# A change to a kernel

A Trainium2 kernel in raw Bass. Each change is traced through the code before it is run; then its result is given, and at the end why.

## The inputs

From the reference program:

~~~python
kernel_name = 'mk_adj_resnorm_d4_adj_r2_a3e782'
~~~

The reference program's inputs, by name, type and shape:

~~~text
x: float32 [64, 128, 128]
adj: float32 [128, 128]
L0_gnn_W1: float32 [256, 128]
L0_gnn_b1: float32 [256]
L0_gnn_g1: float32 [256]
L0_gnn_be1: float32 [256]
L0_gnn_W2: float32 [128, 256]
L0_gnn_b2: float32 [128]
L0_gnn_g2: float32 [128]
L0_gnn_be2: float32 [128]
L1_gnn_W1: float32 [128, 128]
L1_gnn_b1: float32 [128]
L1_gnn_W2: float32 [128, 128]
L1_gnn_b2: float32 [128]
L2_gnn_W_lin: float32 [128, 128]
L2_gnn_W_val: float32 [128, 128]
L2_gnn_a: float32 [4, 32]
L2_gnn_W_out: float32 [128, 128]
L2_gnn_src: int32 [256]
L2_gnn_dst: int32 [256]
L3_gnn_Wg0: float32 [128, 128]
L3_gnn_bg0: float32 [128]
L3_gnn_Wg1: float32 [128, 128]
L3_gnn_bg1: float32 [128]
L3_gnn_Wih: float32 [4, 512, 128]
L3_gnn_Whh: float32 [4, 512, 128]
L3_gnn_bih: float32 [4, 512]
L3_gnn_bhh: float32 [4, 512]
~~~

## The kernel

This version passes the check below. Parts that the changes do not touch are left out, as marked.

~~~python
from contextlib import ExitStack
import numpy as np
import concourse.bass as bass
from concourse import mybir
from concourse.alu_op_type import AluOpType as ALU
FP = mybir.dt.float32
ACT = mybir.ActivationFunctionType
AX = mybir.AxisListType
B, N, D = 64, 128, 128
HID = 256
E = 256
HEADS = 4
DH = D // HEADS
SKIPS = 4
TPG = 4
GW = TPG * D
G = B // TPG
NC0 = HID // 128
EPS = 1e-5
SLOPE = 0.2
COLS = ["b1a", "b1b", "g1a", "g1b", "be1a", "be1b", "b2", "g2", "be2", "l1b1", "l1b2", "bg0", "bg1", "att"]
COL = {name: k for k, name in enumerate(COLS)}
BIH = len(COLS)
BHH = BIH + 4 * SKIPS
NCOL = BHH + 4 * SKIPS
MATS = ["w1a", "w1b", "w2a", "w2b", "l1w1", "l1w2", "wlin", "wval", "wout", "wg0", "wg1"]
MAT = {name: k * 128 for k, name in enumerate(MATS)}
PROBES = 15
PASSES = 3
MID = N // 2
ROUNDS = 2
CUT = 16
DEFLATE = 2.0 * np.sqrt(2.0) / (8.0 * 2.0 ** -24)
TINY = 1e-30
FAR = 1e30
FIRST = 8
SECOND = FIRST + 3 * G + 3
TURN = SECOND + 2 * G + 2
assert TURN + G < N - 2
UNIT_B = {1: 4, 2: 8, 3: 8, 4: 16}
GATE_FN = [ACT.Sigmoid, ACT.Sigmoid, ACT.Tanh, ACT.Sigmoid]
def steps(eng, step, lag):
    head = lag + 2 + lag % 2
    for s in range(head):
        step(s, s % 2)
    with eng.Fori(head, G - 1, 2) as s:
        step(s, 0)
        step(s + 1, 1)
    for s in range(G, G + lag):
        step(s, s % 2)
def on(s, lag):
    return not isinstance(s, int) or 0 <= s - lag < G
def since(g, n):
    return not isinstance(g, int) or g >= n
def build(nc, x, adj, adj_t, cols, mats, wih, whh, edges, out, stop=99):
    ctx = ExitStack()
    with ctx:
        def sb(name, *shape, dt=FP):
            return ctx.enter_context(nc.sbuf_tensor(name, [N, *shape], dt))
        def sem(name):
            return ctx.enter_context(nc.semaphore(name))
        bank = [ctx.enter_context(nc.psum_tensor(f"bank{k}", [128, 512], FP)) for k in range(8)]
        X = sb("X", B * D)
        H = sb("H", NC0 * B * N)
        V2 = H[:, 0:B * D]
        HT = H[:, B * D:2 * B * D]
        OT = sb("OT", B * N)
# ... lines 68 to 75 left out
        ident = identw[:, 1:N + 1]
# ... lines 77 to 85 left out
        A = sb("A", N)
        QT = sb("QT", N)
        VB = sb("VB", N)
        VV = [VB, sb("VC", N)]
        WW = sb("WW", N)
        rowb = sb("rowb", N)
        WB = sb("WB", N)
        scr = sb("scr", N)
        scr2 = sb("scr2", N)
        diag = sb("diag", N)
        off = sb("off", N + 1)
# ... lines 97 to 106 left out
        Z = sb("Z", N)
        gam = sb("gam", N)
        sg = sb("sg", 96)
        ZT = sb("ZT", N)
        U = sb("U", N)
        UT = sb("UT", N)
        buf = [[sb(f"buf{k}{h}", GW) for h in range(2)] for k in range(3)]
        feed = [sb(f"feed{h}", GW) for h in range(2)]
        wide = [sb(f"wide{h}", 2 * GW) for h in range(2)]
        st0 = sb("st0", NC0, G, 6)
        st1 = sb("st1", G, 6)
# ... lines 118 to 131 left out
        both = sb("both", E)
# ... lines 133 to 137 left out
        far_b = sb("far_b", E)
        a_blk = sb("a_blk", HEADS)
        le, pr, scf, scb = [OT[:, k * 2 * E:(k + 1) * 2 * E].rearrange("p (c e) -> p c e", c=2) for k in range(4)]
        logit, attn = [OT[:, k * 2 * E:(k + 1) * 2 * E].rearrange("p (c e) -> p c e", c=2) for k in (4, 5)]
        bsum = sb("bsum", 4 * SKIPS)
        gate = [OT[:, h * 4 * GW:(h + 1) * 4 * GW].rearrange("p (g c) -> p g c", g=4) for h in range(2)]
        cell = [OT[:, (8 + h) * GW:(9 + h) * GW] for h in range(2)]
        tcel = [OT[:, (10 + h) * GW:(11 + h) * GW] for h in range(2)]
        hprev = [OT[:, (12 + h) * GW:(13 + h) * GW] for h in range(2)]
        fc = [OT[:, (14 + h) * GW:(15 + h) * GW] for h in range(2)]
        s_adj, s_x, s_store = sem("adj_in"), sem("x_in"), sem("stored")
        s_mat, s_w = sem("matrices_in"), sem("lstm_edges_in")
        s_const = sem("constants_built")
        s_vec = sem("vector_done")
        s_sq, s_sqr = sem("sqrt_asked"), sem("sqrt_done")
        s_pe, s_ask = sem("tensor_done"), sem("tensor_asked")
        s_row, s_rowc = sem("a_updated"), sem("row_copied")
        s_spread = sem("row_spread")
        s_xturn, s_xcol, s_t, s_flag = sem("x_turned"), sem("x_column_ready"), sem("t_ready"), sem("flags_ready")
        s_xrow, s_prow, s_wcol = sem("x_row_ready"), sem("p_row_ready"), sem("p_column_ready")
        s_vcol, s_vq, s_qt = sem("vcol_ready"), sem("v_qt_done"), sem("qt_updated")
        s_act, s_acta = sem("act_done"), sem("act_asked")
        def stage_sems(prefix, names):
            return {n: sem(f"{prefix}_{n}") for n in names.split()}
        a0 = stage_sems("l0a", "agg agg_copied hid hid_copied")
        c0 = stage_sems("l0c", "relu mm copied")
        d0 = stage_sems("l0d", "affine tr added")
        f1 = stage_sems("l1", "normed fed agg agg_copied hid hid_relu val val_copied res added")
        g2 = stage_sems("l2a", "normed fed tr tr_copied proj q_copied v_copied gath gath_copied lrelu logit logit_copied")
        h2 = stage_sems("l2b", "vals weighted agg agg_copied res added")
        k3 = stage_sems("l3a", "normed fed agg agg_copied lin lin_biased lin_relu agg2 agg2_copied lin2 lin2_biased lin2_relu")
        m3 = stage_sems("lstm", "gates gates_read cell tanh_cell h prod")
        o3 = stage_sems("out", "fed tr added normed")
        block = ctx.enter_context(nc.Block())
        def tile(t, g, k):
            return t[:, bass.ds(g * GW + k * D, D)]
        def group(t, g):
            return t[:, bass.ds(g * GW, GW)]
        def m(name):
            return mat[:, MAT[name]:MAT[name] + 128]
        def c(name):
            return col[:, COL[name]:COL[name] + 1]
        def sc(j):
            return sm[:, j:j + 1]
        RS, CS, DG, T0, DEG, DEG1, DC, DC1, POS, POS1, _, _, SQ, SQ1, DI, DI1, NT, NT1 = range(18)
        SIG, NRM2, SGN, LIVE, DEN, NEGC, PCOL, KDOT, VCOL, WCOL, NV, NW, TWOS = range(20, 33)
        NCV1, BETA, XCOL = range(33, 36)
        DEAD = 47
        LO, HI, STEP, LAM, CNT, GAMR, N2, MX, LABS, LMAX, ROWS = range(36, 47)
        LSTM, done = [], 0
        for w in range(1, SKIPS + 1):
            pairs = B // UNIT_B[w] // 2
            LSTM.append((w, UNIT_B[w], pairs, done))
            done += pairs * 2 * w
        def win(w, b0, i):
            n = N // w
            return HT.rearrange("p (b t) -> p b t", t=N)[:, bass.ds(b0, UNIT_B[w]), i:i + (n - 1) * w + 1:w]
        def cut(t, w):
            n = UNIT_B[w] * (N // w)
            return t[:, 0:n].rearrange("p (b v) -> p b v", b=UNIT_B[w])
        @block.sync
        def _(sp):
            sp.dma_start(adj_sb[:, :], adj).then_inc(s_adj, 16)
            sp.dma_start(adjT_sb[:, :], adj_t).then_inc(s_adj, 16)
            sp.dma_start(col[:, :], cols).then_inc(s_mat, 16)
            sp.dma_start(mat[:, :], mats).then_inc(s_mat, 16)
            for k in range(4):
                b0, b1 = k * B // 4, (k + 1) * B // 4
                sp.dma_start(X[:, b0 * D:b1 * D].rearrange("p (b d) -> p b d", d=D),
                             x[b0:b1].rearrange("b n d -> n b d")).then_inc(s_x, 16)
            sp.dma_start(edge_i[:, :], edges).then_inc(s_w, 16)
            sp.dma_start(wih_sb[:, :, :], wih).then_inc(s_w, 16)
# ... lines 210 to 216 left out
        def _(pool):
# ... lines 218 to 222 left out
            gp.affine_select(out=identw[:, :], in_=identw[:, :], compare_op=ALU.not_equal, fill=1.0, base=1,
                             pattern=[[-1, N + 2]], channel_multiplier=1).then_inc(s_const, 1)
            gp.affine_select(out=head_mask[:, :], in_=head_mask[:, :], compare_op=ALU.is_ge, fill=0.0, base=0,
                             pattern=[[-DH, HEADS]], channel_multiplier=1).then_inc(s_const, 1)
            pool.wait_ge(s_const, 5)
# ... lines 228 to 237 left out
            def feeder(src, ready, fed, used):
                def step(s, par):
                    if on(s, 0):
                        g = s
                        if ready is not None:
                            pool.wait_ge(ready, g + 1)
                        if since(g, 2):
                            pool.wait_ge(used, g - 1)
                        gp.tensor_copy(feed[par][:, :], group(src, g)).then_inc(fed, 1)
                steps(pool, step, 0)
            for k in range(N - 2):
                pool.wait_ge(s_sq, k + 2)
                gp.tensor_scalar(lives[:, k + 1:k + 2], sc(SIG), TINY, None, ALU.is_gt)
                gp.tensor_scalar(sc(DEAD), sc(SIG), TINY, FAR, ALU.is_le, ALU.mult).then_inc(s_flag, 1)
            if stop > 0:
                feeder(X, f1["normed"], f1["fed"], f1["agg"])
# ... lines 254 to 262 left out
        CONSTS = 10
        @block.vector
        def _(dve):
# ... lines 266 to 268 left out
            def did(ins):
                n[0] += 1
                ins.then_inc(s_vec, 1)
                return n[0]
            def link(ins):
                dve.wait_ge(s_vec, did(ins))
            def from_pe():
                pes[0] += 1
                dve.wait_ge(s_pe, pes[0])
            def from_sqrt():
                sqs[0] += 1
                dve.wait_ge(s_sqr, sqs[0])
            def from_act():
                acts[0] += 1
                dve.wait_ge(s_act, acts[0])
            def absolute(o, i):
                return v.scalar_tensor_tensor(out=o, in0=i, scalar=-1.0, in1=i, op0=ALU.mult, op1=ALU.max)
            def dot(o, a, b, tmp):
                return v.scalar_tensor_tensor(out=tmp, in0=a, scalar=1.0, in1=b, op0=ALU.mult, op1=ALU.mult,
                                              accum_out=o)
            def axpy(o, a, s, b):
                return v.scalar_tensor_tensor(out=o, in0=a, scalar=s, in1=b, op0=ALU.mult, op1=ALU.add)
            dve.wait_ge(s_adj, 32)
# ... lines 292 to 300 left out
            did(v.tensor_scalar(sm[:, POS:POS + 2], sm[:, DEG:DEG + 2], 0.0, None, ALU.is_gt))
            v.tensor_scalar(sm[:, DC:DC + 2], sm[:, DEG:DEG + 2], TINY, None, ALU.max).then_inc(s_sq, 1)
            from_sqrt()
            link(v.reciprocal(sm[:, DI:DI + 2], sm[:, SQ:SQ + 2]))
# ... lines 305 to 308 left out
            link(v.tensor_tensor(sm[:, DI:DI + 2], sm[:, DI:DI + 2], sm[:, POS:POS + 2], ALU.mult))
            v.tensor_copy(QT[:, :], ident).then_inc(s_ask, 1)
            link(v.tensor_tensor(scr[:, :], adj_sb[:, :], adjT_sb[:, :], ALU.add))
            link(v.tensor_scalar(A[:, :], ident, sc(DEG), None, ALU.mult))
# ... lines 313 to 317 left out
            v.scalar_tensor_tensor(out=A[:, :], in0=A[:, :], scalar=sc(DI), in1=bank[0][:, 0:N],
                                   op0=ALU.mult, op1=ALU.mult).then_inc(s_row, 1)
            def need(count):
                dve.wait_ge(s_vec, count)
            def finish_batch(stats, k, gamma, beta, width):
                for j, st in enumerate(stats):
                    link(v.bn_aggr(bnp[:, 8 + 2 * j:10 + 2 * j], st))
                mv = bnp[:, 8:8 + 2 * width].rearrange("p (j t) -> p j t", t=2)
                v.tensor_scalar(bnp[:, 12:12 + width], mv[:, :, 1], EPS, None, ALU.add).then_inc(s_acta, 1)
                from_act()
                link(v.reciprocal(bnp[:, 12:12 + width], bnp[:, 14:14 + width]))
                link(v.tensor_tensor(bnp[:, k:k + width], gamma, bnp[:, 12:12 + width], ALU.mult))
                link(v.tensor_tensor(bnp[:, 12:12 + width], mv[:, :, 0], bnp[:, k:k + width], ALU.mult))
                v.tensor_tensor(bnp[:, k + width:k + 2 * width], beta, bnp[:, 12:12 + width],
                                ALU.subtract).then_inc(s_acta, 1)
            def l0_first(k):
                if k == FIRST:
                    dve.wait_ge(s_mat, 2 * 16)
                s = k - FIRST - 2
                if 0 <= s < 3 * G and s % 3:
                    g, j = s // 3, s % 3 - 1
                    dve.wait_ge(a0["hid_copied"], 2 * g + j + 1)
                    did(v.bn_stats(st0[:, j, g, :], H[:, g * GW + j * B * N:g * GW + j * B * N + GW]))
                if s == 3 * G - 1:
                    need(n[0])
                    finish_batch([st0[:, j, :, :].rearrange("p g t -> p (g t)") for j in range(NC0)], 0,
                                 col[:, COL["g1a"]:COL["g1a"] + 2], col[:, COL["be1a"]:COL["be1a"] + 2], 2)
                s = k - SECOND - 3
                if 0 <= s < 2 * G and s % 2 == 0:
                    g = s // 2
                    dve.wait_ge(c0["copied"], g + 1)
                    did(v.bn_stats(st1[:, g, :], OT[:, g * GW:(g + 1) * GW]))
                    if g == G - 1:
                        need(n[0])
                        finish_batch([st1[:, :, :].rearrange("p g t -> p (g t)")], 4, c("g2"), c("be2"), 1)
                g = k - TURN - 1
                if 0 <= g < G:
                    dve.wait_ge(d0["tr"], g + 1)
                    v.tensor_tensor(X[:, g * GW:(g + 1) * GW], bank[6 + g % 2][:, :], X[:, g * GW:(g + 1) * GW],
                                    ALU.add).then_inc(d0["added"], 1)
            def l0_second(k):
                g = k - TURN - 1
                if 0 <= g < G:
                    dve.wait_ge(d0["added"], g + 1)
                    for i in range(TPG):
                        v.bn_stats(stx[:, g * TPG + i, :], X[:, (g * TPG + i) * D:(g * TPG + i + 1) * D])
            for t in (VV[0], VV[1], WB):
                zero = did(v.memset(t[:, :], 0.0))
            need(zero)
            from_pe()
            v.tensor_copy(VV[0][:, 1:N], bank[0][:, 1:N]).then_inc(s_xrow, 1)
            dve.wait_ge(s_xrow, 1)
            sig = did(dot(sc(SIG), VV[0][:, 2:N], VV[0][:, 2:N], scr[:, 2:N]))
            need(sig)
            axpy(sc(NRM2), VV[0][:, 1:2], VV[0][:, 1:2], sc(SIG)).then_inc(s_sq, 1)
            for k in range(N - 2):
                J, J1 = slice(k + 1, N), slice(k + 2, N)
                vv, vn = VV[k % 2], VV[(k + 1) % 2]
                a1 = vv[:, k + 1:k + 2]
                need(sig)
                zero = did(v.tensor_scalar(sc(SGN), a1, 0.0, 0.5, ALU.is_ge, ALU.subtract))
                if k:
                    dve.wait_ge(s_row, k + 1)
                    did(v.memset(WB[:, k:k + 1], 0.0))
                    zero = did(v.memset(vn[:, k:k + 2], 0.0))
                l0_first(k)
                need(zero)
                from_sqrt()
                v.tensor_tensor(off[:, k + 1:k + 2], sc(TWOS), sc(SGN), ALU.mult).then_inc(s_t, 1)
                dve.wait_ge(s_t, k + 1)
                v1 = did(v.tensor_tensor(a1, off[:, k + 1:k + 2], a1, ALU.add))
                need(v1)
                den = did(axpy(sc(DEN), a1, a1, sc(SIG)))
                l0_second(k)
                from_pe()
                dve.wait_ge(s_rowc, k + 1)
                axpy(WB[:, J], rowb[:, J], off[:, k + 1:k + 2], bank[1][:, J]).then_inc(s_prow, 1)
                need(den)
                dve.wait_ge(s_flag, k + 1)
                den = did(v.tensor_scalar(sc(DEN), sc(DEN), sc(DEAD), -0.5, ALU.max, ALU.mult))
                dve.wait_ge(s_prow, k + 1)
                kdot = did(dot(sc(KDOT), vv[:, J], WB[:, J], scr[:, J]))
                need(den)
                negc = did(v.reciprocal(sc(NEGC), sc(DEN)))
                need(negc)
                kap = did(v.tensor_tensor(sc(KDOT), sc(KDOT), sc(NEGC), ALU.mult))
                ncv = did(v.tensor_tensor(sc(NCV1), a1, sc(NEGC), ALU.mult))
                beta = did(v.tensor_tensor(sc(BETA), WB[:, k + 1:k + 2], sc(NEGC), ALU.mult))
                dve.wait_ge(s_vcol, k + 1)
                nv = did(v.tensor_tensor(sc(NV), sc(VCOL), sc(NEGC), ALU.mult))
                need(beta)
                beta = did(axpy(sc(BETA), sc(NCV1), sc(KDOT), sc(BETA)))
                if k < N - 3:
                    y = did(axpy(vn[:, J1], WB[:, J1], sc(NCV1), rowb[:, J1]))
                    b1 = vn[:, k + 2:k + 3]
                    need(y)
                    axpy(vn[:, J1], vv[:, J1], sc(BETA), vn[:, J1]).then_inc(s_xrow, 1)
                dve.wait_ge(s_wcol, k + 1)
                nw = did(v.tensor_tensor(sc(NW), bank[2][:, N + 2:N + 3], sc(NEGC), ALU.mult))
                if k < N - 3:
                    dve.wait_ge(s_xrow, k + 2)
                    sig = did(dot(sc(SIG), vn[:, k + 3:N], vn[:, k + 3:N], scr[:, k + 3:N]))
                need(nw)
                nw = did(axpy(sc(NW), sc(NV), sc(KDOT), sc(NW)))
                if k < N - 3:
                    need(sig)
                    axpy(sc(NRM2), b1, b1, sc(SIG)).then_inc(s_sq, 1)
                need(nw)
                upd = did(axpy(A[:, J], vv[:, J], sc(NW), A[:, J]))
                need(upd)
                axpy(A[:, J], WB[:, J], sc(NV), A[:, J]).then_inc(s_row, 1)
                dve.wait_ge(s_vq, k + 1)
                axpy(QT[:, :], bank[2][:, 0:N], sc(NV), QT[:, :]).then_inc(s_qt, 1)
            dve.wait_ge(s_row, N - 1)
            dve.wait_ge(s_qt, N - 2)
            v.tensor_tensor(VB[:, :], A[:, :], ident, ALU.mult)
            v.tensor_tensor(WB[:, :], A[:, :], above, ALU.mult).then_inc(s_ask, 1)
            from_pe()
            link(v.tensor_copy(diag[:, :], bank[0][:, 0:N]))
            link(v.tensor_scalar(lives[:, 1:N - 1], lives[:, 1:N - 1], -2.0, 1.0, ALU.mult, ALU.add))
            link(v.tensor_tensor(off[:, 1:N - 1], off[:, 1:N - 1], lives[:, 1:N - 1], ALU.mult))
            did(v.tensor_copy(off[:, N - 1:N], bank[0][:, 2 * N - 1:2 * N]))
            did(v.memset(off[:, 0:1], 0.0))
            link(v.memset(off[:, N:N + 1], 0.0))
            did(v.tensor_tensor(noff2[:, :], off[:, :], off[:, :], ALU.mult))
            did(absolute(scr[:, :], off[:, 0:N]))
            link(absolute(WB[:, :], off[:, 1:N + 1]))
            did(v.tensor_scalar(noff2[:, :], noff2[:, :], TINY, -1.0, ALU.max, ALU.mult))
            link(v.tensor_tensor(WB[:, :], WB[:, :], scr[:, :], ALU.add))
            did(v.tensor_tensor(VB[:, :], diag[:, :], WB[:, :], ALU.subtract))
            link(v.tensor_tensor(WB[:, :], diag[:, :], WB[:, :], ALU.add))
            did(v.tensor_reduce(sc(LO), VB[:, :], AX.X, ALU.min))
            link(v.tensor_reduce(sc(HI), WB[:, :], AX.X, ALU.max))
            link(v.tensor_tensor(sc(STEP), sc(HI), sc(LO), ALU.subtract))
            link(v.tensor_scalar(sc(STEP), sc(STEP), 1.0 / (N * PROBES + 1), None, ALU.mult))
            sh = shifted.rearrange("p (i w) -> p i w", w=PROBES)
            pv = pivots.rearrange("p (i w) -> p i w", w=PROBES)
            probe, cnt, cnt2 = sg[:, 64:64 + PROBES], sg[:, 80:80 + PROBES], sg[:, 48:48 + PROBES]
            for ps in range(PASSES):
                link(v.tensor_scalar(probe, (grid_idx if ps == 0 else probe_idx)[:, :], sc(STEP), sc(LO),
                                     ALU.mult, ALU.add))
                link(v.tensor_tensor(sh, diag[:, :].unsqueeze(2).to_broadcast([N, N, PROBES]),
                                     probe.unsqueeze(1).to_broadcast([N, N, PROBES]), ALU.subtract))
                dn = did(v.tensor_copy(pv[:, 0, :], sh[:, 0, :]))
                up = did(v.tensor_copy(pv[:, N - 1, :], sh[:, N - 1, :]))
                for i in range(1, MID + 1):
                    b = N - 1 - i
                    dve.wait_ge(s_vec, dn)
                    r_dn = did(v.reciprocal(cnt, pv[:, i - 1, :]))
                    dve.wait_ge(s_vec, up)
                    if b >= MID:
                        r_up = did(v.reciprocal(cnt2, pv[:, b + 1, :]))
                    dve.wait_ge(s_vec, r_dn)
                    dn = did(axpy(pv[:, i, :], cnt, noff2[:, i:i + 1], sh[:, i, :]))
# ... lines 472 to 478 left out
                if ps == 0:
                    link(v.tensor_tensor(sh, cnt.unsqueeze(1).to_broadcast([N, N, PROBES]),
                                         edge_idx[:, 0:N].unsqueeze(2).to_broadcast([N, N, PROBES]), ALU.is_le))
                    v.tensor_reduce(scr[:, :], sh, AX.X, ALU.add).then_inc(s_ask, 1)
                    from_pe()
                    link(axpy(sc(LO), bank[0][:, 0:1], sc(STEP), sc(LO)))
# ... lines 485 to 610 left out
            def finish_norm():
                me, mo, qe, qo = stx[:, :, 1], stx[:, :, 4], stx[:, :, 2], stx[:, :, 5]
                did(v.tensor_tensor(lnt[:, 0, :], me, mo, ALU.subtract))
                did(v.tensor_tensor(mean[:, :], me, mo, ALU.add))
                link(v.tensor_tensor(lnt[:, 1, :], qe, qo, ALU.add))
                did(v.tensor_tensor(lnt[:, 0, :], lnt[:, 0, :], lnt[:, 0, :], ALU.mult))
                did(v.tensor_scalar(mean[:, :], mean[:, :], 0.5, None, ALU.mult))
                link(v.tensor_scalar(lnt[:, 1, :], lnt[:, 1, :], 1.0 / D, EPS, ALU.mult, ALU.add))
                axpy(lnt[:, 2, :], lnt[:, 0, :], 0.25, lnt[:, 1, :]).then_inc(s_acta, 1)
                from_act()
                link(v.reciprocal(rstd[:, :], lnt[:, 3, :]))
            def normalise(g, signal):
                for k in range(TPG):
                    b = g * TPG + k
                    ins = v.tensor_scalar(tile(X, g, k), tile(X, g, k), mean[:, bass.ds(b, 1)],
                                          rstd[:, bass.ds(b, 1)], ALU.subtract, ALU.mult)
                ins.then_inc(signal, 1)
            def add_and_stats(g, src, ready, signal):
                dve.wait_ge(ready, g + 1)
                v.tensor_tensor(group(X, g), src, group(X, g), ALU.add).then_inc(signal, 1)
                dve.wait_ge(signal, g + 1)
                for k in range(TPG):
                    v.bn_stats(stx[:, bass.ds(g * TPG + k, 1), :], tile(X, g, k))
# ... lines 634 to 661 left out
            def step(s, par):
                if on(s, 0):
                    normalise(s, g2["normed"])
                if on(s, 2):
# ... lines 666 to 668 left out
                    if since(g, 2):
                        dve.wait_ge(g2["gath"], g - 1)
                    v.tensor_copy(buf[1][q][:, :], bank[1][:, :]).then_inc(g2["q_copied"], 1)
                if on(s, 3):
                    g = s - 3
                    q = (par - 3) % 2
                    dve.wait_ge(g2["gath_copied"], g + 1)
                    v.scalar_tensor_tensor(out=wide[q][:, :], in0=wide[q][:, :], scalar=SLOPE, in1=wide[q][:, :],
                                           op0=ALU.mult, op1=ALU.max).then_inc(g2["lrelu"], 1)
                if on(s, 4):
                    g = s - 4
# ... lines 680 to 695 left out
            link(v.tensor_tensor(scf[:, :, :], scf[:, :, :], scb[:, :, :], ALU.max))
            v.tensor_tensor(le[:, :, :], le[:, :, :], scf[:, :, :], ALU.subtract).then_inc(s_acta, 1)
            from_act()
            for k in range(2):
# ... lines 700 to 727 left out
            if stop <= 2:
                for g in range(G):
                    normalise(g, o3["normed"])
                return
            def biased(dst, src, bias):
                return v.tensor_tensor(dst.rearrange("p (b d) -> p b d", d=D), src.rearrange("p (b d) -> p b d", d=D),
                                       bias[:, :].unsqueeze(1).to_broadcast([N, TPG, D]), ALU.add)
            def step(s, par):
                if on(s, 0):
                    normalise(s, k3["normed"])
                if on(s, 2):
                    g = s - 2
                    dve.wait_ge(k3["lin"], g + 1)
                    if since(g, 2):
                        dve.wait_ge(k3["agg2"], g - 1)
                    biased(buf[1][par][:, :], bank[1][:, :], B0).then_inc(k3["lin_biased"], 1)
                if on(s, 4):
                    g = s - 4
# ... lines 746 to 773 left out
            def step(s, par):
                if on(s, 0):
                    add_and_stats(s, bank[par][:, :], o3["tr"], o3["added"])
# ... lines 777 to 782 left out
        def _(act):
            a = nc.scalar
            asked = [0]
            def ask():
                asked[0] += 1
                act.wait_ge(s_acta, asked[0])
            act.wait_ge(s_sq, 1)
            a.activation(sm[:, SQ:SQ + 2], sm[:, DC:DC + 2], ACT.Sqrt).then_inc(s_sqr, 1)
            def l0_norm(k):
                if k == SECOND - 2:
                    ask()
                    a.activation(bnp[:, 14:16], bnp[:, 12:14], ACT.Sqrt).then_inc(s_act, 1)
                    ask()
                if k == TURN - 1:
                    ask()
                    a.activation(bnp[:, 14:15], bnp[:, 12:13], ACT.Sqrt).then_inc(s_act, 1)
                    ask()
            def l0(k):
                s = k - FIRST - 1
                if 0 <= s < 3 * G:
                    g, j = s // 3, s % 3 - 1
                    if j < 0:
                        act.wait_ge(a0["agg"], g + 1)
                        if g:
                            act.wait_ge(a0["hid"], 2 * g)
                        a.activation(buf[0][0][:, :], bank[3][:, :], ACT.Copy).then_inc(a0["agg_copied"], 1)
                    else:
                        act.wait_ge(a0["hid"], 2 * g + j + 1)
                        a.activation(H[:, g * GW + j * B * N:g * GW + j * B * N + GW], bank[4 + j][:, :], ACT.Identity,
                                     bias=col[:, COL["b1a"] + j:COL["b1a"] + j + 1]).then_inc(a0["hid_copied"], 1)
                s = k - SECOND + 2
                if 0 <= s < 2 * G:
                    g, j = s // 2, s % 2
                    hj = H[:, g * GW + j * B * N:g * GW + j * B * N + GW]
                    a.activation(hj, hj, ACT.Relu, scale=bnp[:, j:j + 1], bias=bnp[:, 2 + j:3 + j]
                                 ).then_inc(c0["relu"], 1)
                s = k - SECOND - 2
                if 0 <= s < 2 * G and s % 2 == 0:
                    g = s // 2
                    act.wait_ge(c0["mm"], g + 1)
                    a.activation(OT[:, g * GW:(g + 1) * GW], bank[3 + g % 2][:, :], ACT.Identity, bias=c("b2")
                                 ).then_inc(c0["copied"], 1)
                g = k - TURN + 1
                if 0 <= g < G:
                    if g >= 2:
                        act.wait_ge(d0["tr"], g - 1)
                    a.activation(buf[0][g % 2][:, :], OT[:, g * GW:(g + 1) * GW], ACT.Identity, scale=bnp[:, 4:5],
                                 bias=bnp[:, 5:6]).then_inc(d0["affine"], 1)
            for k in range(N - 1):
                if k < N - 2:
                    act.wait_ge(s_xturn, k + 1)
                    a.activation(sc(XCOL), bank[1][:, 0:1], ACT.Copy).then_inc(s_xcol, 1)
                act.wait_ge(s_sq, k + 2)
                a.activation(sc(TWOS), sc(NRM2), ACT.Sqrt, scale=4.0).then_inc(s_sqr, 1)
                if k < N - 2:
                    act.wait_ge(s_spread, k + 1)
                    if k:
                        act.wait_ge(s_row, k + 1)
                    a.activation(rowb[:, k + 1:N], bank[0][:, k + 1:N], ACT.Copy).then_inc(s_rowc, 1)
                    l0_norm(k)
                    act.wait_ge(s_t, k + 1)
                    act.wait_ge(s_xcol, k + 1)
                    if k:
                        act.wait_ge(s_vq, k)
                    a.activation(sc(VCOL), ident[:, k + 1:k + 2], ACT.Identity, scale=off[:, k + 1:k + 2],
                                 bias=sc(XCOL)).then_inc(s_vcol, 1)
                    l0(k)
            ask()
            a.activation(log_adj[:, :], log_adj[:, :], ACT.Ln).then_inc(s_act, 1)
            def norm_sqrt():
                ask()
                a.activation(lnt[:, 3, :], lnt[:, 2, :], ACT.Sqrt).then_inc(s_act, 1)
            norm_sqrt()
            if stop <= 0:
                return
            def step(s, par):
                if on(s, 1):
                    g = s - 1
                    q = (par - 1) % 2
                    act.wait_ge(f1["agg"], g + 1)
                    if since(g, 2):
                        act.wait_ge(f1["hid"], g - 1)
                    a.activation(buf[0][q][:, :], bank[0][:, :], ACT.Copy).then_inc(f1["agg_copied"], 1)
                if on(s, 2):
                    g = s - 2
                    act.wait_ge(f1["hid"], g + 1)
                    if since(g, 2):
                        act.wait_ge(f1["val"], g - 1)
                    a.activation(buf[1][par][:, :], bank[2][:, :], ACT.Relu, bias=c("l1b1")
                                 ).then_inc(f1["hid_relu"], 1)
            steps(act, step, 4)
# ... lines 874 to 876 left out
            def step(s, par):
                if on(s, 1):
# ... lines 879 to 881 left out
                    if since(g, 2):
                        act.wait_ge(g2["proj"], g - 1)
                    a.activation(buf[0][q][:, :], bank[0][:, :], ACT.Copy).then_inc(g2["tr_copied"], 1)
                if on(s, 2):
                    g = s - 2
                    act.wait_ge(g2["proj"], g + 1)
                    a.activation(group(V2, g), bank[2][:, :], ACT.Copy).then_inc(g2["v_copied"], 1)
                if on(s, 3):
                    g = s - 3
# ... lines 891 to 900 left out
            def step(s, par):
                if on(s, 1):
                    g = s - 1
                    q = (par - 1) % 2
                    act.wait_ge(h2["agg"], g + 1)
                    if since(g, 2):
                        act.wait_ge(h2["res"], g - 1)
                    a.activation(buf[0][q][:, :], bank[2][:, :], ACT.Copy).then_inc(h2["agg_copied"], 1)
            steps(act, step, 2)
            norm_sqrt()
            if stop <= 2:
                return
            def step(s, par):
                if on(s, 1):
# ... lines 915 to 917 left out
                    if since(g, 2):
                        act.wait_ge(k3["lin"], g - 1)
                    a.activation(buf[0][q][:, :], bank[0][:, :], ACT.Copy).then_inc(k3["agg_copied"], 1)
                if on(s, 2):
                    g = s - 2
                    act.wait_ge(k3["lin_biased"], g + 1)
                    a.activation(buf[1][par][:, :], buf[1][par][:, :], ACT.Relu).then_inc(k3["lin_relu"], 1)
                if on(s, 3):
                    g = s - 3
                    q = (par - 3) % 2
                    act.wait_ge(k3["agg2"], g + 1)
                    if since(g, 2):
                        act.wait_ge(k3["lin2"], g - 1)
                    a.activation(buf[2][q][:, :], bank[2][:, :], ACT.Copy).then_inc(k3["agg2_copied"], 1)
                if on(s, 4):
                    g = s - 4
# ... lines 934 to 957 left out
        def _(pe):
            t = nc.tensor
            asked = [0]
            def ask():
                asked[0] += 1
                pe.wait_ge(s_ask, asked[0])
            def spread(dst, column, sel):
                return t.matmul(dst, column.to_broadcast([N, N]), sel, start=True, stop=True)
            def turn(dst, src):
                return t.transpose(dst, src, ident)
            def row_to_col(dst, rows):
                return t.transpose(dst, rows[0:1, :], ident[0:1, 0:1])
            def turn_col(dst, column):
                return t.transpose(dst, column.to_broadcast([N, N]), ident)
            ask()
            turn_col(bank[0][:, 0:N], sc(DI))
            turn_col(bank[0][:, N:2 * N], sc(DI1)).then_inc(s_pe, 1)
            def l0(k, half):
                w = slice(half * GW // 2, (half + 1) * GW // 2)
                s = k - FIRST
                if s == 0 and half == 0:
                    pe.wait_ge(s_x, 4 * 16)
                    pe.wait_ge(s_mat, 2 * 16)
                ins = done = None
                if 0 <= s < 3 * G:
                    g, j = s // 3, s % 3 - 1
                    if j < 0:
                        done = a0["agg"]
                        for i in (2 * half, 2 * half + 1):
                            b = g * TPG + i
                            ins = t.matmul(bank[3][:, i * N:(i + 1) * N], X[:, b * D:(b + 1) * D], AhT[:, :],
                                           start=True, stop=True)
                    else:
                        if half == 0:
                            pe.wait_ge(a0["agg_copied"], g + 1)
                            if g:
                                pe.wait_ge(a0["hid_copied"], 2 * g - 1 + j)
                        done = a0["hid"]
                        ins = t.matmul(bank[4 + j][:, w], mat[:, j * 128:(j + 1) * 128], buf[0][0][:, w],
                                       start=True, stop=True)
                s = k - SECOND
                if 0 <= s < 2 * G:
                    g, w = s // 2, slice(s % 2 * GW // 2, (s % 2 + 1) * GW // 2)
                    if half == 0 and s % 2 == 0:
                        pe.wait_ge(c0["relu"], NC0 * (g + 1))
                        if g >= 2:
                            pe.wait_ge(c0["copied"], g - 1)
                    h0 = g * GW + half * B * N
                    ins = t.matmul(bank[3 + g % 2][:, w],
                                   mat[:, MAT["w2a"] + half * 128:MAT["w2a"] + (half + 1) * 128],
                                   H[:, h0 + w.start:h0 + w.stop], start=(half == 0), stop=(half == NC0 - 1))
                    done = c0["mm"] if s % 2 else None
                g = k - TURN
                if 0 <= g < G:
                    if half == 0:
                        pe.wait_ge(d0["affine"], g + 1)
                        if g >= 2:
                            pe.wait_ge(d0["added"], g - 1)
                    done = d0["tr"]
                    for i in (2 * half, 2 * half + 1):
                        ins = turn(bank[6 + g % 2][:, i * N:(i + 1) * N], buf[0][g % 2][:, i * N:(i + 1) * N])
                if half == 1 and done is not None:
                    ins.then_inc(done, 1)
            pe.wait_ge(s_row, 1)
            spread(bank[0][:, 1:N], identw[:, 1:2], A[:, 1:N]).then_inc(s_pe, 1)
            pe.wait_ge(s_xrow, 1)
            row_to_col(bank[1][:, 0:1], VV[0]).then_inc(s_xturn, 1)
            for k in range(N - 2):
                J = slice(k + 1, N)
                if k:
                    pe.wait_ge(s_rowc, k)
                pe.wait_ge(s_row, k + 1)
                spread(bank[0][:, J], identw[:, k + 2:k + 3], A[:, J]).then_inc(s_spread, 1)
                pe.wait_ge(s_xcol, k + 1)
                spread(bank[1][:, J], sc(XCOL), A[:, J]).then_inc(s_pe, 1)
                pe.wait_ge(s_vcol, k + 1)
                if k:
                    pe.wait_ge(s_qt, k)
                spread(bank[2][:, 0:N], sc(VCOL), QT[:, :]).then_inc(s_vq, 1)
                l0(k, 0)
                pe.wait_ge(s_prow, k + 1)
                row_to_col(bank[2][:, N + 2:N + 3], WB).then_inc(s_wcol, 1)
                if k < N - 3:
                    pe.wait_ge(s_xrow, k + 2)
                    row_to_col(bank[1][:, 0:1], VV[(k + 1) % 2]).then_inc(s_xturn, 1)
                l0(k, 1)
            pe.wait_ge(s_row, N - 1)
            ask()
            t.matmul(bank[0][:, 0:N], ones[:, :], VB[:, :], start=True, stop=True)
            t.matmul(bank[0][:, N:2 * N], ones[:, :], WB[:, :], start=True, stop=True).then_inc(s_pe, 1)
            ask()
            t.matmul(bank[0][:, 0:1], scr[:, :], ones[:, 0:1], start=True, stop=True).then_inc(s_pe, 1)
            ask()
            turn_col(bank[0][:, 0:N], sc(LABS)).then_inc(s_pe, 1)
            ask()
            turn(bank[0][:, 0:N], Z[:, :]).then_inc(s_pe, 1)
            ask()
            t.matmul(bank[0][:, 0:N], QT[:, :], ZT[:, :], start=True, stop=True)
            t.matmul(bank[0][:, N:2 * N], ZT[:, :], QT[:, :], start=True, stop=True).then_inc(s_pe, 1)
            ask()
            pe.wait_ge(s_w, 3 * 16)
# ... lines 1059 to 1061 left out
            turn_col(bank[1][:, N:2 * N], c("bg0"))
            turn_col(bank[1][:, 2 * N:3 * N], sc(RS)).then_inc(s_pe, 1)
            ask()
            for k in range(2):
                t.matmul(bank[0][:, 0:E], ef[:, k:k + 1].to_broadcast([N, N]), perm[:, k, :],
                         start=(k == 0), stop=(k == 1))
            for k in range(2):
                ins = t.matmul(bank[1][:, 0:E], ef[:, 2 + k:3 + k].to_broadcast([N, N]), perm[:, k, :],
                               start=(k == 0), stop=(k == 1))
            ins.then_inc(s_pe, 1)
            ask()
            turn(bank[1][:, 0:N], src_hot[:, 0:N])
            turn(bank[1][:, N:2 * N], src_hot[:, N:2 * N])
            t.matmul(bank[0][:, 0:E], adj_sb[:, :], src_hot[:, :], start=True, stop=True).then_inc(s_pe, 1)
            ask()
            t.matmul(bank[0][:, 0:E], ones[:, :], key_row, start=True, stop=True).then_inc(s_pe, 1)
            pe.wait_ge(s_acta, 5)
            pe.wait_ge(d0["added"], G)
            if stop <= 0:
                return
            def step(s, par):
# ... lines 1083 to 1091 left out
                if on(s, 2):
                    g = s - 2
                    pe.wait_ge(f1["agg_copied"], g + 1)
                    if since(g, 1):
                        pe.wait_ge(f1["hid_relu"], g)
                    t.matmul(bank[2][:, :], m("l1w1"), buf[0][par][:, :], start=True, stop=True).then_inc(f1["hid"], 1)
                if on(s, 3):
                    g = s - 3
# ... lines 1100 to 1107 left out
                if on(s, 4):
                    g = s - 4
                    pe.wait_ge(f1["val_copied"], g + 1)
                    if since(g, 1):
                        pe.wait_ge(f1["added"], g)
                    t.matmul(bank[6][:, :], UT[:, :], buf[2][par][:, :], start=True, stop=True).then_inc(f1["res"], 1)
            steps(pe, step, 4)
            if stop <= 1:
# ... lines 1116 to 1161 left out
            for k in range(2):
                for ch in range(2):
                    ins = turn(bank[k][:, ch * N:(ch + 1) * N], logit[:, ch, k * N:(k + 1) * N])
            ins.then_inc(s_pe, 1)
            ask()
            for ch in range(2):
                for k in range(2):
                    ins = turn(bank[2 + ch][:, k * N:(k + 1) * N], pr[:, k, ch * N:(ch + 1) * N])
            ins.then_inc(s_pe, 1)
            def step(s, par):
                if on(s, 0):
# ... lines 1173 to 1266 left out
            def step(s, par):
                if on(s, 0):
                    g = s
                    if since(g, 2):
                        pe.wait_ge(o3["added"], g - 1)
                    pe.wait_ge(o3["fed"], g + 1)
                    for k in range(TPG):
                        ins = turn(bank[par][:, k * N:(k + 1) * N], feed[par][:, k * N:(k + 1) * N])
                    ins.then_inc(o3["tr"], 1)
            steps(pe, step, 0)
def kernel(**inputs):
# ... lines 1278 to 1283 left out
    args = {k: nc.dram_tensor(k, a.shape, _mybir.dt.from_np(a.dtype), kind="ExternalInput").ap()
            for k, a in arrays.items()}
    out = nc.dram_tensor("out", (B, N, D), _mybir.dt.float32, kind="ExternalOutput").ap()
# ... lines 1287 to 1311 left out
~~~

## The check

Each version is built for the chip and then run in the instruction-level simulator with its race detector on. The run must end, and the outputs must be finite and agree with the reference within bounds. A version can fail by a data race, a semaphore race, a deadlock, NaN or inf, wrong values, a read of memory that it has not written, or a refusal by the build. The simulator fills memory that was never written with NaN and refuses most reads of bytes that still belong to an earlier tile.

## Change 1, to the kernel above

~~~diff
--- before.py
+++ after.py
@@ -153,7 +153,7 @@
         s_pe, s_ask = sem("tensor_done"), sem("tensor_asked")
         s_row, s_rowc = sem("a_updated"), sem("row_copied")
         s_spread = sem("row_spread")
-        s_xturn, s_xcol, s_t, s_flag = sem("x_turned"), sem("x_column_ready"), sem("t_ready"), sem("flags_ready")
+        s_xturn, s_flag, s_pp = sem("x_turned"), sem("flags_ready"), sem("p_for_scalar")
         s_xrow, s_prow, s_wcol = sem("x_row_ready"), sem("p_row_ready"), sem("p_column_ready")
         s_vcol, s_vq, s_qt = sem("vcol_ready"), sem("v_qt_done"), sem("qt_updated")
         s_act, s_acta = sem("act_done"), sem("act_asked")
@@ -181,7 +181,7 @@
             return sm[:, j:j + 1]
         RS, CS, DG, T0, DEG, DEG1, DC, DC1, POS, POS1, _, _, SQ, SQ1, DI, DI1, NT, NT1 = range(18)
         SIG, NRM2, SGN, LIVE, DEN, NEGC, PCOL, KDOT, VCOL, WCOL, NV, NW, TWOS = range(20, 33)
-        NCV1, BETA, XCOL = range(33, 36)
+        NCV1, BETA = range(33, 35)
         DEAD = 47
         LO, HI, STEP, LAM, CNT, GAMR, N2, MX, LABS, LMAX, ROWS = range(36, 47)
         LSTM, done = [], 0
@@ -353,7 +353,7 @@
                 g = k - TURN - 1
                 if 0 <= g < G:
                     dve.wait_ge(d0["tr"], g + 1)
-                    v.tensor_tensor(X[:, g * GW:(g + 1) * GW], bank[6 + g % 2][:, :], X[:, g * GW:(g + 1) * GW],
+                    v.tensor_tensor(X[:, g * GW:(g + 1) * GW], bank[3 + g % 2][:, :], X[:, g * GW:(g + 1) * GW],
                                     ALU.add).then_inc(d0["added"], 1)
             def l0_second(k):
                 g = k - TURN - 1
@@ -368,66 +368,71 @@
             v.tensor_copy(VV[0][:, 1:N], bank[0][:, 1:N]).then_inc(s_xrow, 1)
             dve.wait_ge(s_xrow, 1)
             sig = did(dot(sc(SIG), VV[0][:, 2:N], VV[0][:, 2:N], scr[:, 2:N]))
+            did(v.tensor_scalar(sc(SGN), VV[0][:, 1:2], 0.0, 0.5, ALU.is_ge, ALU.subtract))
             need(sig)
             axpy(sc(NRM2), VV[0][:, 1:2], VV[0][:, 1:2], sc(SIG)).then_inc(s_sq, 1)
             for k in range(N - 2):
                 J, J1 = slice(k + 1, N), slice(k + 2, N)
                 vv, vn = VV[k % 2], VV[(k + 1) % 2]
-                a1 = vv[:, k + 1:k + 2]
-                need(sig)
-                zero = did(v.tensor_scalar(sc(SGN), a1, 0.0, 0.5, ALU.is_ge, ALU.subtract))
+                a1, b1 = vv[:, k + 1:k + 2], vn[:, k + 2:k + 3]
                 if k:
                     dve.wait_ge(s_row, k + 1)
                     did(v.memset(WB[:, k:k + 1], 0.0))
-                    zero = did(v.memset(vn[:, k:k + 2], 0.0))
-                l0_first(k)
-                need(zero)
+                    did(v.memset(vn[:, k:k + 2], 0.0))
+                need(n[0])
                 from_sqrt()
-                v.tensor_tensor(off[:, k + 1:k + 2], sc(TWOS), sc(SGN), ALU.mult).then_inc(s_t, 1)
-                dve.wait_ge(s_t, k + 1)
+                t = did(v.tensor_tensor(off[:, k + 1:k + 2], sc(TWOS), sc(SGN), ALU.mult))
+                need(t)
+                dve.wait_ge(s_xturn, k + 1)
+                if k:
+                    dve.wait_ge(s_vq, k)
+                axpy(sc(VCOL), ident[:, k + 1:k + 2], off[:, k + 1:k + 2], bank[1][:, 0:1]).then_inc(s_vcol, 1)
                 v1 = did(v.tensor_tensor(a1, off[:, k + 1:k + 2], a1, ALU.add))
+                if k:
+                    axpy(QT[:, :], bank[2][:, 0:N], sc(NV), QT[:, :]).then_inc(s_qt, 1)
                 need(v1)
                 den = did(axpy(sc(DEN), a1, a1, sc(SIG)))
+                l0_first(k)
+                need(den)
+                dve.wait_ge(s_flag, k + 1)
+                need(did(v.tensor_scalar(sc(DEN), sc(DEN), sc(DEAD), -0.5, ALU.max, ALU.mult)))
+                need(did(v.reciprocal(sc(NEGC), sc(DEN))))
+                ncv = did(v.tensor_tensor(sc(NCV1), a1, sc(NEGC), ALU.mult))
+                dve.wait_ge(s_vcol, k + 1)
+                if k:
+                    dve.wait_ge(s_qt, k)
+                nv = did(v.tensor_tensor(sc(NV), sc(VCOL), sc(NEGC), ALU.mult))
                 l0_second(k)
                 from_pe()
-                dve.wait_ge(s_rowc, k + 1)
-                axpy(WB[:, J], rowb[:, J], off[:, k + 1:k + 2], bank[1][:, J]).then_inc(s_prow, 1)
-                need(den)
-                dve.wait_ge(s_flag, k + 1)
-                den = did(v.tensor_scalar(sc(DEN), sc(DEN), sc(DEAD), -0.5, ALU.max, ALU.mult))
-                dve.wait_ge(s_prow, k + 1)
-                kdot = did(dot(sc(KDOT), vv[:, J], WB[:, J], scr[:, J]))
-                need(den)
-                negc = did(v.reciprocal(sc(NEGC), sc(DEN)))
-                need(negc)
+                kdot = did(dot(sc(KDOT), vv[:, J], bank[1][:, J], scr[:, J]))
+                beta = did(v.tensor_tensor(sc(BETA), bank[1][:, k + 1:k + 2], sc(NEGC), ALU.mult))
+                if k < N - 3:
+                    need(ncv)
+                    dve.wait_ge(s_rowc, k + 1)
+                    y = did(axpy(vn[:, J1], bank[1][:, J1], sc(NCV1), rowb[:, J1]))
+                need(beta)
                 kap = did(v.tensor_tensor(sc(KDOT), sc(KDOT), sc(NEGC), ALU.mult))
-                ncv = did(v.tensor_tensor(sc(NCV1), a1, sc(NEGC), ALU.mult))
-                beta = did(v.tensor_tensor(sc(BETA), WB[:, k + 1:k + 2], sc(NEGC), ALU.mult))
-                dve.wait_ge(s_vcol, k + 1)
-                nv = did(v.tensor_tensor(sc(NV), sc(VCOL), sc(NEGC), ALU.mult))
-                need(beta)
-                beta = did(axpy(sc(BETA), sc(NCV1), sc(KDOT), sc(BETA)))
-                if k < N - 3:
-                    y = did(axpy(vn[:, J1], WB[:, J1], sc(NCV1), rowb[:, J1]))
-                    b1 = vn[:, k + 2:k + 3]
-                    need(y)
-                    axpy(vn[:, J1], vv[:, J1], sc(BETA), vn[:, J1]).then_inc(s_xrow, 1)
                 dve.wait_ge(s_wcol, k + 1)
                 nw = did(v.tensor_tensor(sc(NW), bank[2][:, N + 2:N + 3], sc(NEGC), ALU.mult))
+                need(kap)
+                beta = did(axpy(sc(BETA), sc(NCV1), sc(KDOT), sc(BETA)))
+                need(nw)
+                nw = did(axpy(sc(NW), sc(NV), sc(KDOT), sc(NW)))
+                if k < N - 3:
+                    need(beta)
+                    axpy(vn[:, J1], vv[:, J1], sc(BETA), vn[:, J1]).then_inc(s_xrow, 1)
+                need(nw)
+                upd = did(axpy(A[:, J], vv[:, J], sc(NW), A[:, J]))
                 if k < N - 3:
                     dve.wait_ge(s_xrow, k + 2)
                     sig = did(dot(sc(SIG), vn[:, k + 3:N], vn[:, k + 3:N], scr[:, k + 3:N]))
-                need(nw)
-                nw = did(axpy(sc(NW), sc(NV), sc(KDOT), sc(NW)))
-                if k < N - 3:
+                    did(v.tensor_scalar(sc(SGN), b1, 0.0, 0.5, ALU.is_ge, ALU.subtract))
                     need(sig)
                     axpy(sc(NRM2), b1, b1, sc(SIG)).then_inc(s_sq, 1)
-                need(nw)
-                upd = did(axpy(A[:, J], vv[:, J], sc(NW), A[:, J]))
                 need(upd)
                 axpy(A[:, J], WB[:, J], sc(NV), A[:, J]).then_inc(s_row, 1)
-                dve.wait_ge(s_vq, k + 1)
-                axpy(QT[:, :], bank[2][:, 0:N], sc(NV), QT[:, :]).then_inc(s_qt, 1)
+            dve.wait_ge(s_vq, N - 2)
+            axpy(QT[:, :], bank[2][:, 0:N], sc(NV), QT[:, :]).then_inc(s_qt, 1)
             dve.wait_ge(s_row, N - 1)
             dve.wait_ge(s_qt, N - 2)
             v.tensor_tensor(VB[:, :], A[:, :], ident, ALU.mult)
@@ -829,9 +834,6 @@
                     a.activation(buf[0][g % 2][:, :], OT[:, g * GW:(g + 1) * GW], ACT.Identity, scale=bnp[:, 4:5],
                                  bias=bnp[:, 5:6]).then_inc(d0["affine"], 1)
             for k in range(N - 1):
-                if k < N - 2:
-                    act.wait_ge(s_xturn, k + 1)
-                    a.activation(sc(XCOL), bank[1][:, 0:1], ACT.Copy).then_inc(s_xcol, 1)
                 act.wait_ge(s_sq, k + 2)
                 a.activation(sc(TWOS), sc(NRM2), ACT.Sqrt, scale=4.0).then_inc(s_sqr, 1)
                 if k < N - 2:
@@ -840,12 +842,8 @@
                         act.wait_ge(s_row, k + 1)
                     a.activation(rowb[:, k + 1:N], bank[0][:, k + 1:N], ACT.Copy).then_inc(s_rowc, 1)
                     l0_norm(k)
-                    act.wait_ge(s_t, k + 1)
-                    act.wait_ge(s_xcol, k + 1)
-                    if k:
-                        act.wait_ge(s_vq, k)
-                    a.activation(sc(VCOL), ident[:, k + 1:k + 2], ACT.Identity, scale=off[:, k + 1:k + 2],
-                                 bias=sc(XCOL)).then_inc(s_vcol, 1)
+                    act.wait_ge(s_pp, k + 1)
+                    a.activation(WB[:, k + 1:N], bank[6][:, k + 1:N], ACT.Copy).then_inc(s_prow, 1)
                     l0(k)
             ask()
             a.activation(log_adj[:, :], log_adj[:, :], ACT.Ln).then_inc(s_act, 1)
@@ -1015,7 +1013,7 @@
                             pe.wait_ge(d0["added"], g - 1)
                     done = d0["tr"]
                     for i in (2 * half, 2 * half + 1):
-                        ins = turn(bank[6 + g % 2][:, i * N:(i + 1) * N], buf[0][g % 2][:, i * N:(i + 1) * N])
+                        ins = turn(bank[3 + g % 2][:, i * N:(i + 1) * N], buf[0][g % 2][:, i * N:(i + 1) * N])
                 if half == 1 and done is not None:
                     ins.then_inc(done, 1)
             pe.wait_ge(s_row, 1)
@@ -1028,9 +1026,11 @@
                     pe.wait_ge(s_rowc, k)
                 pe.wait_ge(s_row, k + 1)
                 spread(bank[0][:, J], identw[:, k + 2:k + 3], A[:, J]).then_inc(s_spread, 1)
-                pe.wait_ge(s_xcol, k + 1)
-                spread(bank[1][:, J], sc(XCOL), A[:, J]).then_inc(s_pe, 1)
                 pe.wait_ge(s_vcol, k + 1)
+                spread(bank[1][:, J], sc(VCOL), A[:, J]).then_inc(s_pe, 1)
+                if k:
+                    pe.wait_ge(s_prow, k)
+                spread(bank[6][:, J], sc(VCOL), A[:, J]).then_inc(s_pp, 1)
                 if k:
                     pe.wait_ge(s_qt, k)
                 spread(bank[2][:, 0:N], sc(VCOL), QT[:, :]).then_inc(s_vq, 1)
~~~

### Trace

1. Hunks in order.
   - Semaphores: `s_xcol` and `s_t` go, `s_pp` comes.
   - `XCOL` is dropped from the `sm` column names.
   - `l0_first` reads `bank[3 + g % 2]` instead of `bank[6 + g % 2]`.
   - The DVE loop is rewritten: VCOL on DVE, the QT update one trip late, p read from `bank[1]`, and SGN computed at the end of a trip.
   - ACT loses the XCOL and VCOL activations and gains `WB <- bank[6]` with `s_prow`.
   - PE turns go to banks 3/4. `spread` of VCOL goes into `bank[1]` (`s_pe`) and `bank[6]` (`s_pp`).

2. Banks 3/4, with G=16, SECOND=59, TURN=93. Can a turn land on a c0 result still being read? The last c0 copy is ACT `l0(91)`. DVE at k=92 waits `c0["copied"]` 16, runs `finish_batch` and raises `s_acta`. ACT asks in `l0_norm(92)`, then does the affine for g=0, and PE at k=93 waits `d0["affine"]` 1. That chain covers both banks. Between turns, g=2 waits `d0["added"]` 1, so DVE has left bank 3. Hidden-stage use of banks 4 and 5 ends earlier still. Closed.

3. Bank 6. The PE write at trip k waits `s_prow` k, and ACT reads after `s_pp` k+1. At k=0 nothing was there. At k=125 PE waits `s_prow` 126 before the transpose, so ACT has finished before the later `bank[6]` use.

4. Bank 1. Column 0 is written by `row_to_col` (`s_xturn` k+1) and read by DVE in the VCOL `axpy` after `dve.wait_ge(s_xturn, k + 1)`. PE next writes the bank after `s_vcol` k+1, which that read raises. DVE then reads `bank[1][:, J]` in kdot, beta and y after `from_pe()`. PE's next write is `row_to_col` after `s_xrow` k+2, and that increment follows `need(beta)`, whose count includes kdot and y. No PE write meets a DVE read. The Trainium skill's PSUM page makes two engines on one bank and quadrant an error, so this order matters; it holds.

5. Bank 2 and the late QT update. Trip k waits `s_vq` k, then `axpy(QT, bank[2][:, 0:N], sc(NV), QT)` raises `s_qt` to k. Is NV still the old one? The new `nv` is issued after `dve.wait_ge(s_qt, k)`, so yes. PE waits `s_qt` k before rewriting `bank[2]`. The transpose to column N+2 in trip k-1 was already met by `s_wcol` k, and it leaves data in columns 0:N alone. Count: trips 1..125 give 125, the tail update gives 126, matching `wait_ge(s_qt, N - 2)`. The tail waits `s_vq` 126 first.

6. VCOL has a new writer. Old readers are PE's three spreads; `s_vq` k is on the last of them, and the skill's TensorE page says matmuls complete in program order. DVE's own reader `nv` finished under later `need` counts. `off` is complete through `need(t)`. Operands: `ident` and `off` in SBUF, one PSUM tensor; legal. VCOL is now x + off·e, so the spread gives the whole p, replacing `rowb*off + bank[1]`. The values agree.

7. WB now has ACT as writer. Readers: PE `row_to_col` after `s_prow` k+1, and DVE `axpy(A, WB, NV)`, which waits no `s_prow`. Is that open? DVE waited `s_wcol` k+1, raised by the PE transpose that itself waited `s_prow` k+1; ordered. WAR: ACT at k≥1 waited `s_row` k+1, behind the last DVE read and, through `s_wcol` k, the PE read. At k=0 the memset precedes `s_vcol`, `s_pp`. The memset of column k is disjoint from ACT's `k + 1:N`, and PE sees it through `s_vcol`.

8. A. PE reads it in three spreads. DVE's `upd` follows `s_wcol` k+1, later on PE than all three. `rowb` is read only by y after `s_rowc` k+1, and ACT rewrites it after `s_row`. Closed.

9. Scalars on DVE. SGN is written before the loop and at the end of each k<125, read after `need(n[0])`. `v1` overwrites a1 after `s_xturn` k+1, so PE's read of VV is past. SIG is rewritten after the trip's `s_flag` wait, so the Pool read is past. kap follows `need(beta)`, a count including kdot; the final beta and NW follow `need(kap)`. `vn` follows `need(beta)`, which includes y. `need(sig)` precedes NRM2, and `need(upd)` precedes the second A update. `vn`'s memset columns k, k+1 do not meet y's k+2:. Algebra for BETA, NW and `vn` equals the old.

10. Deadlock. ACT trip k: sqrt, rowb, `l0_norm`, `s_pp`, WB, `l0`. At k=57 `l0_norm` waits for DVE's `finish_batch`; DVE reaches `l0_first(57)` needing only this trip's sqrt (already issued), `s_xturn` 58, `s_vq` 57 and `hid_copied` 32 from ACT `l0(56)`. `from_act` is then served. At k=92 `c0["copied"]` 16 comes from `l0(91)`. PE `l0(k,0)` may wait for ACT `l0(k)` (for example `agg_copied` at k=9), but the bank 6 spread with `s_pp` is issued before it. DVE `l0_first` waits `d0["tr"]` g+1, raised in PE's second half of trip k-1 after `s_xrow` k+1, already given. No cycle.

11. Counts. `s_xturn`: 1 + 125 = 126, the last DVE wait. `s_sq`: 1+1+125 = 127; ACT's last trip waits 128, whose source lies in lines left out and is not altered in the diff. Whether unprinted lines use `s_t`, `s_xcol` or `XCOL` cannot be seen; every printed use is removed.

12. Forecast: nothing found fails. The riskiest new access is ACT's write of WB against DVE's direct read, closed by `dve.wait_ge(s_wcol, k + 1)` through PE's `pe.wait_ge(s_prow, k + 1)`. The late QT read of bank 2 is next, closed by PE's `s_qt` wait. A pass is expected.

Verdict before the run: it passes the check (chance of passing: 88 in 100).

### Result

The version passed the check.

## Why change 1 passed

A near version failed with a data race:

~~~text
PsumBankConflict: PSUM bank conflict (core 0): DVE READ(bank1) and the earlier Activation READ(bank1) both use PSUM bank 1, partitions 0-31, and nothing orders them: the earlier instruction is Activation instruction #4 and engine DVE is only synchronized with Activation instructions through #2.
Prior Instruction I-12637 : ACT Activation wait:S[tensor_done]>=3 out=[dt.float32@WB_set+1:[[128, 128], [1, 127]]] in=[dt.float32@bank1_set+1:[[512, 128], [1, 127]], 0, 1, 0] func=ActivationFunctionType.Copy  update:S[p_row_ready]++1
[cut]
~~~

From that version to this one:

~~~diff
--- before.py
+++ after.py
@@ -154,5 +154,5 @@
         s_row, s_rowc = sem("a_updated"), sem("row_copied")
         s_spread = sem("row_spread")
-        s_xturn, s_flag = sem("x_turned"), sem("flags_ready")
+        s_xturn, s_flag, s_pp = sem("x_turned"), sem("flags_ready"), sem("p_for_scalar")
         s_xrow, s_prow, s_wcol = sem("x_row_ready"), sem("p_row_ready"), sem("p_column_ready")
         s_vcol, s_vq, s_qt = sem("vcol_ready"), sem("v_qt_done"), sem("qt_updated")
@@ -354,5 +354,5 @@
                 if 0 <= g < G:
                     dve.wait_ge(d0["tr"], g + 1)
-                    v.tensor_tensor(X[:, g * GW:(g + 1) * GW], bank[6 + g % 2][:, :], X[:, g * GW:(g + 1) * GW],
+                    v.tensor_tensor(X[:, g * GW:(g + 1) * GW], bank[3 + g % 2][:, :], X[:, g * GW:(g + 1) * GW],
                                     ALU.add).then_inc(d0["added"], 1)
             def l0_second(k):
@@ -843,6 +843,6 @@
                     a.activation(rowb[:, k + 1:N], bank[0][:, k + 1:N], ACT.Copy).then_inc(s_rowc, 1)
                     l0_norm(k)
-                    act.wait_ge(s_pe, k + 3)
-                    a.activation(WB[:, k + 1:N], bank[1][:, k + 1:N], ACT.Copy).then_inc(s_prow, 1)
+                    act.wait_ge(s_pp, k + 1)
+                    a.activation(WB[:, k + 1:N], bank[6][:, k + 1:N], ACT.Copy).then_inc(s_prow, 1)
                     l0(k)
             ask()
@@ -1014,5 +1014,5 @@
                     done = d0["tr"]
                     for i in (2 * half, 2 * half + 1):
-                        ins = turn(bank[6 + g % 2][:, i * N:(i + 1) * N], buf[0][g % 2][:, i * N:(i + 1) * N])
+                        ins = turn(bank[3 + g % 2][:, i * N:(i + 1) * N], buf[0][g % 2][:, i * N:(i + 1) * N])
                 if half == 1 and done is not None:
                     ins.then_inc(done, 1)
@@ -1029,4 +1029,7 @@
                 pe.wait_ge(s_vcol, k + 1)
                 spread(bank[1][:, J], sc(VCOL), A[:, J]).then_inc(s_pe, 1)
+                if k:
+                    pe.wait_ge(s_prow, k)
+                spread(bank[6][:, J], sc(VCOL), A[:, J]).then_inc(s_pp, 1)
                 if k:
                     pe.wait_ge(s_qt, k)
~~~

The easiest break was the shared use of p. DVE now reads p straight from `bank[1]` in `dot(sc(KDOT), vv[:, J], bank[1][:, J], scr[:, J])` and in `beta`, while ACT must copy the same p into `WB`. If ACT also takes it from `bank[1]`, two engines read one bank with no wait between them.

The near version did that: `a.activation(WB[:, k + 1:N], bank[1][:, k + 1:N], ACT.Copy)` after `act.wait_ge(s_pe, k + 3)`. Its message names Activation #4, waiting `tensor_done>=3`, which is k=0, against a DVE read of bank 1. DVE was synchronized only through #2, the first TWOS sqrt, so the DVE read comes before `dve.wait_ge(s_rowc, k + 1)`: likely `kdot`.

The rule, two engines on one bank and quadrant, reads included, stands in the message and on the skill's PSUM page.

This version writes p twice. `spread(bank[6][:, J], sc(VCOL), A[:, J]).then_inc(s_pp, 1)` gives ACT its own bank, and `pe.wait_ge(s_prow, k)` keeps the next write behind ACT's read. The turns moved to `bank[3 + g % 2]`, leaving bank 6 free in the loop. In `bank[1]`, DVE and PE alternate through `s_xturn`, `s_vcol`, `s_pe` and `s_xrow`.

The trace in hindsight. Steps 3 and 4 decided it: bank 6 is ordered between PE and ACT, and bank 1 between PE and DVE. Neither says that ACT must stay out of bank 1 while DVE reads it, the hazard that the near version met; step 12 names `WB` as the riskiest access instead.

Step 10, "needing only this trip's sqrt", is false: at k=57 DVE also waits `s_row` 58. DVE raises that itself in trip 56, so no cycle follows.

Step 11 left the source of the 128th `s_sq` increment and unprinted uses of the removed names open; the finished run settles that the wait was met and the build found no stale name. The bank order on a chip is not run.

To carry over. When one engine is switched to read a PSUM result directly and a second engine still copies that result, check that the two reads are ordered or use different banks, since two unordered reads of one bank and quadrant already conflict.
